# A change to a kernel

A Trainium2 kernel in raw Bass. Each change is traced through the code before it is run; then its result is given, and at the end why.

## The inputs

From the reference program:

~~~python
kernel_name = 'mk_early_fusion_d1_tok_img768_r4_a8b857'
~~~

The reference program's inputs, by name, type and shape:

~~~text
x: float32 [32, 224, 224, 3]
txt: float32 [32, 77, 192]
L0_tok_W: float32 [3840, 192]
L0_tok_b: float32 [192]
L0_attn_ln_w: float32 [192]
L0_attn_w_comp: float32 [192, 128]
L0_attn_w_qkv: float32 [128, 576]
L0_attn_w_reso: float32 [128, 48]
L0_attn_qn_w: float32 [16]
L0_attn_kn_w: float32 [16]
L0_attn_w_outgate: float32 [128, 192]
L0_attn_head_decay: float32 [12]
L0_attn_temperature: float32 [1]
L0_attn_w_proj: float32 [192, 192]
L0_attn_memn_w: float32 [192]
L0_attn_ffn_ln_w: float32 [192]
L0_attn_w1: float32 [192, 512]
L0_attn_w2: float32 [192, 512]
L0_attn_w3: float32 [512, 192]
L0_ffn_router_w: float32 [8, 192]
L0_ffn_w1: float32 [8, 192, 768]
L0_ffn_b1: float32 [8, 768]
L0_ffn_w2: float32 [8, 768, 192]
L0_ffn_b2: float32 [8, 192]
~~~

## The kernel

This version passes the check below. Parts that the changes do not touch are left out, as marked.

~~~python
import concourse.bass as bass
from concourse import mybir
from contextlib import ExitStack
import numpy as np
B, IMG, P16, CIN, D = 32, 224, 16, 3, 192
G = IMG // P16
NPATCH, NTXT = G * G, 77
L = NPATCH + NTXT
CH = 91
NCH = L // CH
H, DH = 12, 16
GR = 3
# ... lines 13 to 16 left out
T = 384
TC = T // 128
# ... lines 19 to 21 left out
ROW = D + 2
# ... lines 23 to 71 left out
class Memory:
    def __init__(self, nc, ctx):
        self.nc, self.ctx = nc, ctx
        self.psum = ctx.enter_context(nc.psum_tensor("psum", [128, 8, 512], f32))
        self.ps = [self.psum[:, k, :] for k in range(8)]
        self.X, self.Y = self.ps[:4], [self.ps[4:6], self.ps[6:8]]
        self.cst = self.sb("cst", [128, CONST.shape[1]])
        self.pad = self.sb("idle_rows", [128, TC, ROW])
        self.base = self.sb("expert_fill", [CH, NCH, E])
        self.table = self.sb("task_table", [1, 2, NTASK], i32)
        self.ld = self.sem("block_weights_loaded")
        self.wcomp, self.wproj = self.sb("w_comp", [KD, 2, LAT]), self.sb("w_proj", [KD, 2, D])
        self.wlat = self.sb("w_latent", [LAT, NQK + NREST])
        self.w12, self.w3 = self.sb("w_12", [KD, 2, 2, HID]), self.sb("w_3", [128, HID // 128, D])
        self.wr = self.sb("w_router", [KD, 2, CW])
        self.lnw = self.sb("norm_weights", [KD, 3, 2])
        self.qkw = self.sb("qk_norm_w", [CH, 2, DH])
        self.temp, self.decay = self.sb("temperature", [CH, 1]), self.sb("decay", [CH, H])
        self.b1, self.ld_b1 = self.sb("expert_b1", [128, E, F // 128]), self.sem("expert_b1_loaded")
        self.h0 = nc.dram_tensor("tokens", (B + 2, L, D), f32, kind="Internal").ap()
        self.xs = nc.dram_tensor("dispatched", (E * CAP + T * (IDLE + 1), ROW), f32, kind="Internal").ap()
    def sb(self, name, shape, dt=f32):
        return self.ctx.enter_context(self.nc.sbuf_tensor(name, shape, dt))
    def sem(self, name):
        return self.ctx.enter_context(self.nc.semaphore(name))
# ... lines 97 to 99 left out
def patches(nc, mem, I):
    NG, HALF, WH = 4, G // 2, IMG * CIN // 2
    with ExitStack() as ctx:
# ... lines 103 to 125 left out
        def _(sp):
# ... lines 127 to 132 left out
            def load(half, rows):
                for g, gy in enumerate(rows):
                    sp.dma_start(xi[half][32 * g:32 * g + 32, :, :],
                                 xr[:, gy, :, half * WH:(half + 1) * WH]).then_inc(ld_x[half], 16)
            def store(half, rows):
                for g, gy in enumerate(rows):
# ... lines 139 to 189 left out
        def _(dve):
# ... lines 191 to 210 left out
            def tile(base, rows, edge, os_wait):
                def copy_out(u):
# ... lines 213 to 216 left out
                    nc.vector.tensor_tensor(os_[half][0:rows, at * D:(at + 1) * D],
                                            Y[(u // 2) % 2][u % 2][0:rows, 0:D],
                                            bias[0:rows, :], ALU.add).then_inc(ob, 1)
                for u in range(U):
                    dve.wait_ge(tp, base + u + 1)
                    nc.vector.tensor_copy(xt[:, u % 2, 1, :].rearrange("p (c r) -> p c r", c=CIN)[:, :, 0:rows],
                                          X[2 * (u % 2) + 1][:, 0:CIN * 128].rearrange("p (c r) -> p c r", c=CIN)[:, :, 0:rows]
# ... lines 224 to 232 left out
        def _(act):
            def tile(base, loads, rows):
                def pack(u):
# ... lines 236 to 238 left out
                    src = xi[half][0:rows, :, at * 48:(at + 1) * 48].rearrange("p y (x c) -> p c y x", c=CIN)
                    nc.scalar.activation(xp[0:rows, u % 2, :].rearrange("p (c y x) -> p c y x", c=CIN, y=P16),
# ... lines 241 to 246 left out
                for u in range(U):
                    act.wait_ge(tp, base + u + 1)
                    nc.scalar.activation(xt[:, u % 2, 0, :].rearrange("p (c r) -> p c r", c=CIN)[:, :, 0:rows],
                                         X[2 * (u % 2)][:, 0:CIN * 128].rearrange("p (c r) -> p c r", c=CIN)[:, :, 0:rows],
# ... lines 251 to 289 left out
        def _(pe):
            pe.wait_ge(ld_c, 16)
            ident = mem.c("ident")
            def transposes(u, base, rows):
                pe.wait_ge(packed, base + u + 1)
                for hh in range(2):
                    for c in range(CIN):
                        src = xp[0:rows, u % 2, (2 * c + hh) * 128:(2 * c + hh + 1) * 128]
                        last = nc.tensor.transpose(X[2 * (u % 2) + hh][:, c * 128:c * 128 + rows], src,
                                                   ident[0:rows, 0:rows])
                last.then_inc(tp, 1)
            def products(u, base, rows, edge):
# ... lines 302 to 305 left out
                parts = [(0, 32, (1, 0)), (32, 64, (0, 1))] if edge else [(0, rows, (0, 0))]
# ... lines 307 to 314 left out
            def tile(base, rows, edge):
                transposes(0, base, rows)
                for u in range(U):
                    if u + 1 < U:
                        transposes(u + 1, base, rows)
                    products(u, base, rows, edge)
# ... lines 321 to 325 left out
def sequences(nc, mem, I, out):
# ... lines 327 to 331 left out
    with ExitStack() as ctx:
# ... lines 333 to 356 left out
        sm = sb("scores", [CH, 2, 4, GR * CH])
# ... lines 358 to 362 left out
        row = sb("rows", [CH, 2, 2, NCH, ROW])
        lg = sb("logits", [CH, NCH, E])
# ... lines 365 to 390 left out
        st_mm, st_d, sc_mm, sc_d, pv_mm = sem("state_mm"), sem("state_masked"), sem("score_mm"), sem("score_masked"), sem("pv_mm")
        ot_a, ot_mm = sem("att_sum_copied"), sem("att_sum_transposed")
# ... lines 393 to 408 left out
        bank = mem.ps
# ... lines 410 to 412 left out
        def waiter(eng, n):
            return lambda s, k=0, per=1: eng.wait_ge(s, n * per + (k + 1))
        class Seq:
            def __init__(self, i, m):
                self.n, self.lane, self.half = i * 2 + m, m % 2, i + m // 2
        none = lambda *stages: None
        def periods(eng, begin, end):
# ... lines 420 to 425 left out
            for m in range(FIRST):
                begin(*at_edge(m))
                end(*at_edge(m))
            begin(*at_edge(FIRST))
            with eng.Fori(0, LOOPS) as i:
                for u in range(FIRST, FIRST + 2):
                    end(*stages(i, u))
                    begin(*stages(i, u + 1))
            end(*at_edge(FIRST + 2 * LOOPS))
            for m in range(FIRST + 2 * LOOPS + 1, B + 4):
                begin(*at_edge(m))
                end(*at_edge(m))
        @block.sync
        def _(sp):
# ... lines 440 to 453 left out
            def period(f, a, b, t, o):
                if b:
                    waiter(sp, b.n)(h_used)
                    sp.dma_start(hb[:, b.lane], mem.h0[bass.ds(b.n + 2, 1), :, :].rearrange(
                        "o (c p) d -> p (o c) d", c=NCH)).then_inc(ld_hb[b.lane], 16)
                if f:
                    waiter(sp, f.n)(xln_done)
                    sp.dma_start(hh[:, f.lane], mem.h0[bass.ds(f.n + 2, 1), :, :].rearrange(
                        "o (c p) d -> p (o c) d", c=NCH)).then_inc(ld_h[f.lane], 16)
                if b:
                    waiter(sp, b.n)(h2_done)
# ... lines 465 to 479 left out
        def _(dve):
# ... lines 481 to 509 left out
            V.tensor_copy(pad_x[:, :, D], c("padid")).then_inc(pad_ready, 1)
            cosc, sinc = [c(k, CH).rearrange("p (c d) -> p c d", c=NCH) for k in ("cos", "sin")]
            s(V.tensor_scalar(qkw[:, :, :], qkw[:, :, :], 9.0 / 64.0, None, ALU.mult))
            for k in range(2):
                wb = qkw[:, k, :].unsqueeze(1).to_broadcast([CH, NCH, DH])
                s(V.tensor_tensor(COS[:, :, k, :], cosc, wb, ALU.mult))
                for half in range(2):
                    o = slice(half * 8, half * 8 + 8)
                    wp = qkw[:, k, 8 - half * 8:16 - half * 8].unsqueeze(1).to_broadcast([CH, NCH, 8])
                    s(V.tensor_tensor(SIN[:, :, k, o], sinc[:, :, o], wp, ALU.mult))
            dve.wait_ge(act_tables, 1)
            s(V.tensor_scalar(decay[:, :], decay[:, :], 0.325, 0.625, ALU.mult, ALU.add))
            s(V.tensor_scalar(decay[:, :], decay[:, :], 1e-5, 0.999, ALU.max, ALU.min))
            dve.sem_inc(tables, 1)
            dve.wait_ge(act_tables, 2 + NCH)
            s(V.tensor_scalar(limit[:, :, :], df[:, :, :], 1e-35, None, ALU.max))
            s(V.reciprocal(limit[:, :, :], limit[:, :, :]))
            s(V.tensor_scalar(limit[:, :, :], limit[:, :, :], 1e-5, None, ALU.mult))
            s(V.tensor_scalar(idf[:, :, :], df[:, :, :], 1e-8, None, ALU.add))
            s(V.reciprocal(idf[:, :, :], idf[:, :, :]))
            s(V.tensor_scalar(decay[:, :], decay[:, :], -1.0, 1.0, ALU.mult, ALU.add))
            s(V.tensor_tensor(idf[:, :, :], idf[:, :, :], decay[:, :].unsqueeze(1).to_broadcast([CH, NCH, H]), ALU.mult))
            s(V.tensor_copy(ve[:, :, :, DH], idf[:, :, :]))
# ... lines 533 to 540 stand in the diff
                        self.k += 1
                    meanwhile()
                    dve.wait_ge(front_step, self.n * FRONT + self.k)
                def gate_argument(self):
                    self.wait(rest_a, NCH - 1, NCH)
                    par = tg[:, :, 0:NPAR].rearrange("p c (h j) -> p c h j", j=4)
                    g = [gt[:, j, :] for j in range(6)]
                    g3 = lambda a: a.rearrange("p (c h) -> p c h", c=NCH)
                    self.link(V.tensor_tensor(g3(g[0]), par[:, :, :, 1], par[:, :, :, 3], ALU.subtract),
                              V.tensor_scalar(g3(g[3]), par[:, :, :, 2], 1.0, None, ALU.add))
                    self.link(V.tensor_tensor(g[1], g[0], g[0], ALU.mult),
                              V.scalar_tensor_tensor(g3(g[3]), par[:, :, :, 0], 1.0, g3(g[3]), ALU.add, ALU.mult))
                    self.link(V.tensor_scalar(g[2], g[1], COS_POLY[7], None, ALU.mult))
                    cosine = lambda p: V.scalar_tensor_tensor(g[2], g[2], COS_POLY[p], g[1], ALU.add, ALU.mult)
                    self.link(cosine(6))
                    self.link(cosine(5))
                    self.link(cosine(4))
                    self.link(cosine(3))
                    self.link(cosine(2))
                    self.link(cosine(1))
                    V.scalar_tensor_tensor(g[2], g[2], COS_POLY[0], g[3], ALU.add, ALU.mult).then_inc(gate_arg, 1)
                def rotate(self, q, half):
                    a, o = [t[:, q * NQK:(q + 1) * NQK].rearrange("p (k h d) -> p k h d", k=2, d=DH) for t in (qa, qd)]
# ... lines 564 to 575 left out
                def head_norm(self, k):
# ... lines 577 to 582 left out
                    dve.wait_ge(front_step, self.n * FRONT + self.k)
# ... lines 584 to 609 left out
                                    ALU.mult).then_inc(qk_rot, 1)
                def gate(self):
                    self.wait(gate_th)
                    self.link(V.tensor_scalar(gt[:, 4, :], gt[:, 4, :], 0.6, 0.5, ALU.mult, ALU.add))
                    self.link(V.tensor_scalar(gt[:, 4, :], gt[:, 4, :], 0.05, 0.95, ALU.max, ALU.min))
                    V.tensor_tensor(gt[:, 5, :], gt[:, 4, :], idf[:, :, :].rearrange("p c h -> p (c h)"),
                                    ALU.mult).then_inc(gate_w, 1)
                def features(self, q):
                    self.wait(qk_exp, q, NCH)
                    hd = lambda t: t[:, q * NQK:(q + 1) * NQK].rearrange("p (h d) -> p h d", d=DH)
                    V.scalar_tensor_tensor(qf[:, q * 2 * H:(q + 1) * 2 * H, 0:DH], hd(qb), 1.0, hd(qa), ALU.min, ALU.add).then_inc(qf_done, 1)
                def end(self):
                    assert self.k == FRONT, self.k
            class Attention:
                def __init__(self, a):
                    self.n, self.lane, self.k, self.wait = a.n, a.lane, 0, waiter(dve, a.n)
                def link(self, ins):
                    ins.then_inc(att_step, 1)
                    self.k += 1
                    dve.wait_ge(att_step, self.n * ATT + self.k)
                def state(self, k):
                    self.wait(st_mm, k, 2)
                    V.tensor_tensor(states[:, k, :, :, 0:VE],
# ... lines 633 to 640 stand in the diff
                                        c("causal", CH).unsqueeze(1).unsqueeze(1).to_broadcast([CH, 2, GR, CH]),
                                        ALU.mult).then_inc(sc_d, 1)
                def sums(self, q, n, k):
                    self.wait(ot_mm, q // 2, 2)
                    o = mem.psum[0:CH, k:k + n, 0:H * 32].rearrange("p c (h e) -> p c h e", e=32)
                    d = dn[:, q:q + n, :]
                    self.link(V.tensor_tensor(d, o[:, :, :, DH], limit[:, q:q + n, :], ALU.max))
                    self.link(V.reciprocal(d, d))
                    return V.tensor_tensor(att[:, self.lane, q:q + n, 0:D].rearrange("p c (h d) -> p c h d", d=DH), o[:, :, :, 0:DH],
                                           d.unsqueeze(3).to_broadcast([CH, n, H, DH]), ALU.mult)
                def end(self):
                    assert self.k == ATT, self.k
            class Back:
                def __init__(self, b):
                    self.n, self.lane, self.wait = b.n, b.lane, waiter(dve, b.n)
                def project(self):
                    self.wait(att_rs)
                    self.wait(pr_mm)
                    for q in range(NCH):
                        last = V.scalar_tensor_tensor(x1[:, q, 0:D], bank[2 + q // 2][0:CH, (q % 2) * D:(q % 2 + 1) * D],
                                                      rr[:, 0, q:q + 1], g2[:, self.lane, q, :], ALU.mult, ALU.mult)
                    last.then_inc(pr_d, 1)
                    self.wait(pr_d)
                    self.wait(xln_done)
                    V.tensor_tensor(x1[:, :, 0:D], x1[:, :, 0:D], xln[:, self.lane], ALU.add).then_inc(x1_done, 1)
                def hidden(self, m):
                    self.wait(f_silu, m, 4)
                    if m == 3:
                        V.scalar_tensor_tensor(th[:, m, :], th[:, m, :], 1.0, bank[FB[m]][:, 0:L], ALU.add, ALU.mult).then_inc(f_half, 1)
                        self.wait(f_half)
                        V.scalar_tensor_tensor(hid[:, m, :], th[:, m, :], 0.5, bank[FB[m] + 1][:, 0:L], ALU.mult, ALU.mult).then_inc(f_d, 1)
                        return
                    V.tensor_tensor(hid[:, m, :], th[:, m, :], bank[FB[m] + 1][:, 0:L], ALU.mult).then_inc(f_d, 1)
                def residual(self):
                    self.wait(h2_free)
                    self.wait(h_used)
                    self.wait(w3_mm)
                    V.tensor_tensor(h2[:, self.lane, 0:3:2, :], hx[:, 0:3:2, :], bank[2][0:CH, 0:2 * D].rearrange("p (c d) -> p c d", c=2), ALU.add)
                    V.tensor_tensor(h2[:, self.lane, 1, :], hx[:, 1, :], bank[3][0:CH, 0:D], ALU.add).then_inc(h2_done, 1)
            class Tail:
                def __init__(self, t):
                    self.n, self.lane, self.k, self.wait = t.n, t.lane, 0, waiter(dve, t.n)
# ... lines 683 to 691 left out
                def norm_out(self):
                    self.wait(rstd2_done)
                    self.wait(row_free)
                    for q in range(NCH):
                        last = V.tensor_scalar(row[:, self.lane, 0, q, 0:D], h2[:, self.lane, q, :], mv[:, 1, q, 0:1], rs[:, 1, q:q + 1],
# ... lines 697 to 711 left out
                    self.link(V.tensor_copy(tf[:, :, :], mi[:, :, 0:2]))
                    self.link(V.tensor_tensor(oh[:, :, :, :], c("expert", CH).unsqueeze(1).unsqueeze(1).to_broadcast([CH, NCH, 2, E]),
                                              tf[:, :, :].unsqueeze(3).to_broadcast([CH, NCH, 2, E]), ALU.is_equal))
                    V.tensor_tensor(ohs[:, :, :], oh[:, :, 0, :], oh[:, :, 1, :], ALU.add).then_inc(oh_done, 1)
                def place(self, ins):
                    ins.then_inc(place_step, 1)
                    self.k += 1
                    dve.wait_ge(place_step, self.n * PLACES + self.k)
                def places(self):
                    self.wait(rk_mm)
                    before = bank[3][0:CH, 0:NCH * E].rearrange("p (c e) -> p c e", c=NCH)
                    total = bank[3][0:CH, 32:32 + NCH * E].rearrange("p (c e) -> p c e", c=NCH)
                    self.place(V.tensor_tensor(base[:, 1, :], base[:, 0, :], total[:, 0, :], ALU.add))
                    self.place(V.tensor_tensor(base[:, 2, :], base[:, 1, :], total[:, 1, :], ALU.add))
                    self.place(V.tensor_tensor(rk[:, :, :], before, base[:, :, :], ALU.add))
                    V.tensor_tensor(base[:, 0, :], base[:, 2, :], total[:, 2, :], ALU.add).then_inc(rk_read, 1)
                    self.place(V.tensor_tensor(rp[:, :, :, :], oh[:, :, :, :], rk[:, :, :].unsqueeze(2).to_broadcast([CH, NCH, 2, E]), ALU.mult))
                    self.place(V.tensor_reduce(de[:, :, :], rp[:, :, :, :], AX.X, ALU.add))
                    V.tensor_copy(di[:, self.lane], de[:, :, :])
                    self.wait(ew_tanh)
                    V.tensor_scalar(row[:, self.lane, 0, :, D + 1], ew[:, 1, :], -0.5, 0.5, ALU.mult, ALU.add)
                    V.tensor_scalar(row[:, self.lane, 1, :, D + 1], ew[:, 1, :], 0.5, 0.5, ALU.mult, ALU.add).then_inc(dest_done, 1)
# ... lines 734 to 744 stand in the diff
                    norm_in(f_)
                if t:
                    t.norm_out()
# ... lines 748 to 754 stand in the diff
                    t.top()
            def period_end(f_, a_, b_, t_, o_):
                f, a = f_ and Front(f_), a_ and Attention(a_)
                b = b_ and Back(b_)
                if a:
                    a.sums(0, 2, 0)
                    a.sums(2, 1, 6).then_inc(att_done, 1)
                    a.end()
                if f:
                    f.head_norm(b)
                    if b:
                        b.hidden(2)
                    for q in range(NCH):
                        f.features(q)
                    if b:
                        b.hidden(3)
                    f.gate_argument()
# ... lines 772 to 782 stand in the diff
            first = lambda name, m=None: c(name, 1)[:, 0:m]
            s(V.tensor_tensor(cnt[:, :], mem.base[0:1, 0, :], first("base", E), ALU.subtract))
            s(V.tensor_copy(tail[:, :], mem.base[0:1, 0, :]))
            s(V.tensor_tensor(cmp_[:, :, :], cnt[:, :].unsqueeze(2).to_broadcast([1, E, RSTEPS]),
                              first("steps", RSTEPS).unsqueeze(1).to_broadcast([1, E, RSTEPS]), ALU.is_gt))
            s(V.tensor_reduce(tiles[:, :], cmp_[:, :, :], AX.X, ALU.add))
            s(V.tensor_tensor(mix[:, :, :], tiles[:, :].unsqueeze(1).to_broadcast([1, E, E]),
                              first("upto", E * E).rearrange("o (a b) -> o a b", a=E), ALU.mult))
            s(V.tensor_reduce(cum[:, :], mix[:, :, :], AX.X, ALU.add))
            task = first("task", NTASK)
            s(V.tensor_tensor(ind[:, :, :], cum[:, :].unsqueeze(1).to_broadcast([1, NTASK, E]),
                              task.unsqueeze(2).to_broadcast([1, NTASK, E]), ALU.is_le))
            s(V.tensor_reduce(ej[:, :], ind[:, :, :], AX.X, ALU.add))
            s(V.tensor_tensor(indt[:, :, :], ind[:, :, :], tiles[:, :].unsqueeze(1).to_broadcast([1, NTASK, E]), ALU.mult))
            s(V.tensor_reduce(bef[:, :], indt[:, :, :], AX.X, ALU.add))
            s(V.tensor_tensor(bef[:, :], task, bef[:, :], ALU.subtract))
            s(V.tensor_scalar(bef[:, :], bef[:, :], float(T), None, ALU.mult))
            s(V.scalar_tensor_tensor(off[:, :], ej[:, :], float(CAP), bef[:, :], ALU.mult, ALU.add))
            s(V.tensor_copy(table[:, 0, :], off[:, :]))
            s(V.tensor_scalar(ej[:, :], ej[:, :], float(E - 1), None, ALU.min))
            s(V.tensor_copy(table[:, 1, :], ej[:, :]))
            dve.sem_inc(table_ready, 1)
        @block.scalar
        def _(act):
# ... lines 807 to 813 left out
            class Front:
                def __init__(self, f):
                    self.lane, self.wait = f.lane, waiter(act, f.n)
# ... lines 817 to 842 left out
                def gate(self):
                    self.wait(gate_arg)
                    A(gt[:, 4, :], gt[:, 2, :], ACT.Tanh, scale=temp[:, :]).then_inc(gate_th, 1)
# ... lines 846 to 855 left out
            class Attention:
                def __init__(self, a):
                    self.wait = waiter(act, a.n)
# ... lines 859 to 861 left out
            class Back:
                def __init__(self, b):
                    self.lane, self.wait = b.lane, waiter(act, b.n)
                def sumsq(self, j, src, ready, done):
                    self.wait(ready)
                    for q in range(NCH):
                        last = A(junk[:, j, q, :], src[:, q, :], ACT.Square, scale=SCALE_MEAN, accum_out=sa[:, j, q:q + 1])
                    last.then_inc(done, 1)
                def norm2(self):
                    self.wait(x1_rs)
                    for q in range(NCH):
                        last = A(xn2[:, q, :], x1[:, q, 0:D], ACT.Copy, scale=rr[:, 1, q:q + 1])
                    last.then_inc(xn2_done, 1)
                def copy_t(self, ready, done, k):
                    self.wait(ready)
                    A(xb[:, :, :], two(k, L), ACT.Copy).then_inc(done, 1)
                def silu(self, m):
                    self.wait(f_mm, m, 4)
                    if m < 3:
                        A(th[:, m, :], bank[FB[m]][:, 0:L], ACT.Silu).then_inc(f_silu, 1)
                    else:
                        A(th[:, m, :], bank[FB[m]][:, 0:L], ACT.Tanh, scale=0.5).then_inc(f_silu, 1)
            class Tail:
                def __init__(self, t):
                    self.lane, self.wait = t.lane, waiter(act, t.n)
                def copy_t(self):
                    self.wait(fl_t)
                    A(xb[:, :, :], two(2, L), ACT.Copy).then_inc(fl_a, 1)
                def row(self):
                    self.wait(flat_done)
                    A(row[:, self.lane, 1, :, 0:D], row[:, self.lane, 0, :, 0:D], ACT.Copy).then_inc(row_copied, 1)
                def top(self):
                    self.wait(top_done)
                    A(ew[:, 1, :], ew[:, 0, :], ACT.Tanh, scale=0.5).then_inc(ew_tanh, 1)
            def period(f_, a_, b_, t_, o_):
                f, a = f_ and Front(f_), a_ and Attention(a_)
                b, t = b_ and Back(b_), t_ and Tail(t_)
                if b:
                    b.sumsq(0, att[:, b.lane], att_done, att_ss)
                    b.copy_t(at_t, at_a, 2)
                if a:
                    a.sums(0)
# ... lines 904 to 910 stand in the diff
                if a:
                    a.sums(1)
                if f:
                    f.norm_out(0, xln[:, f.lane])
                if b:
                    b.norm2()
                if a:
                    a.sums(2)
# ... lines 919 to 924 stand in the diff
                if b:
                    b.copy_t(x2_t, x2_a, 4)
                if f:
                    f.squares()
                    f.qk()
                    f.rest(0, 1, 2)
                if b:
                    for m in range(3):
                        b.silu(m)
                if f:
                    f.features(0, 1, 2)
                if b:
                    b.silu(3)
                if f:
                    f.qk_t(0, 1, 2)
                    f.gate()
                    A(warm[:, :], c("tokno", CH)[:, 0:1], ACT.Silu)
            periods(act, none, period)
        @block.gpsimd
        def _(pool):
            PO = nc.gpsimd
            pool.sem_inc(row_free, 2)
            pool.sem_inc(h2_free, 2)
# ... lines 948 to 951 left out
            def norm(n):
                waiter(pool, n)(var_done)
                PO.tensor_tensor(rs[:, 0, :], ve2[:, 0, :], mhalf[:, 0:2 * NCH], ALU.pow).then_inc(rstd_step, 1)
                waiter(pool, n)(rstd_step)
                PO.tensor_tensor(nb[:, :, :].rearrange("p j q -> p (j q)"), nm[:, :, :].rearrange("p j q -> p (j q)"), rs[:, 0, :],
                                 ALU.mult).then_inc(rstd_done, 1)
            def values(n):
                wait = waiter(pool, n)
                wait(gate_w)
                wait(rest_a, NCH - 1, NCH)
                PO.tensor_tensor(ve[:, :, :, 0:DH], v[:, :, :].rearrange("p c (h d) -> p c h d", d=DH),
                                 gt[:, 5, :].rearrange("p (c h) -> p c h", c=NCH).unsqueeze(3).to_broadcast([CH, NCH, H, DH]),
                                 ALU.mult).then_inc(ve_done, 1)
            def root(n, j, ready, done):
                wait = waiter(pool, n)
                wait(ready)
                PO.tensor_tensor(rr[:, j, :], sa[:, j, :], mhalf[:, 0:NCH], ALU.pow).then_inc(done, 1)
            def rank(t):
                wait = waiter(pool, t.n)
                wait(var2_done)
                PO.tensor_tensor(rs[:, 1, 0:NCH], ve2[:, 1, 0:NCH], mhalf[:, 0:NCH], ALU.pow).then_inc(rstd2_done, 1)
            def numbers(t):
                wait = waiter(pool, t.n)
# ... lines 975 to 978 left out
                for j in range(2):
                    last = PO.tensor_copy(row[:, t.lane, j, :, D], tokno[:, :])
                last.then_inc(rows_numbered, 1)
            def residual(b):
                pool.wait_ge(ld_hb[b.lane], b.half * 16 + 16)
                waiter(pool, b.n)(x1_done)
                PO.tensor_tensor(hx[:, :, :], hb[:, b.lane], x1[:, :, 0:D], ALU.add).then_inc(h_used, 1)
            def scatter(t):
                wait = waiter(pool, t.n)
# ... lines 988 to 991 left out
                for q in range(NCH):
                    for j in range(2):
                        PO.indirect_dma_start(out=mem.xs, out_offset=bass.IndirectOffsetOnAxis(ap=di[:, t.lane, q, j:j + 1], axis=0),
                                              in_=row[:, t.lane, j, q, :], in_offset=None).then_inc(sent[t.lane], 16)
# ... lines 996 to 998 left out
            def period(f, a, b, t, o):
# ... lines 1000 to 1007 left out
                if b:
                    root(b.n, 1, x1_ss, x1_rs)
                    residual(b)
                if o:
                    scatter(o)
                if f:
                    values(f.n)
# ... lines 1015 to 1019 left out
        def _(pe):
# ... lines 1021 to 1034 left out
            class Front:
                def __init__(self, f):
                    self.wait = waiter(pe, f.n)
                def x_t(self):
                    self.wait(xn_done)
                    transpose_rows(xn, xn_t)
                def latent(self):
                    self.wait(xt_done)
                    for kk in range(2):
                        last = MM(bank[2][:, 0:L], wcomp[:, kk, :], xt[:, kk, :], start=(kk == 0), stop=(kk == 1))
                    last.then_inc(lat_mm, 1)
                def qk(self, b):
                    self.wait(lat_done)
                    for q in range(NCH):
                        if b and q == 1:
                            b.wait(x2_a)
                        MM(bank[QK[q]][0:CH, 0:NQK], lat[:, q * CH:(q + 1) * CH], wlat[:, 0:NQK],
                           start=True, stop=True).then_inc(qk_mm, 1)
                def rest(self):
                    for q in range(NCH):
                        MM(bank[REST[q]][0:CH, 0:NREST], lat[:, q * CH:(q + 1) * CH], wlat[:, NQK:],
                           start=True, stop=True).then_inc(rest_mm, 1)
                def qk_t(self, q):
                    self.wait(qf_done, q, NCH)
                    if q == 2:
                        self.wait(tq_a, 0, NCH)
                    for kk in range(2):
                        for g in range(GR):
                            h0 = (q * 2 + kk) * H + 4 * g
                            last = TR(bank[QT[q] + kk][:, g * CH:(g + 1) * CH],
                                      qf[:, h0:h0 + 4, :].rearrange("p h d -> p (h d)"), ident)
                    last.then_inc(tq_mm, 1)
            class Attention:
                def __init__(self, a):
                    self.wait = waiter(pe, a.n)
# ... lines 1070 to 1080 left out
                def scores(self, q):
                    if q == 0:
                        self.wait(tq_a, 2, NCH)
                    for g in range(GR):
                        for r in range(4):
                            if q and g == 0:
                                self.wait(sc_d, 2 * (q - 1) + r // 2, 2 * NCH)
                            product = MM(bank[SC[r]][0:CH, g * CW:(g + 1) * CW], qt[32 * r:32 * r + 32, 1, g, q * CH:(q + 1) * CH],
                                         qt[32 * r:32 * r + 32, 0, g, q * CH:q * CH + CW], start=True, stop=True)
                            if g == GR - 1:
                                product.then_inc(sc_mm, 1)
                def values(self, q):
                    self.wait(sc_d, 2 * q + 1, 2 * NCH)
                    if q < 2:
                        self.wait(st_d, 1, 2)
                    else:
                        self.wait(ot_a, 0, NCH)
                    to = bank[(7, 6, 7)[q]]
                    for g in range(GR):
                        t = slice(g * CH, (g + 1) * CH)
                        if q:
                            MM(to[:, t], states[:, q - 1, g].rearrange("p r e -> p (r e)"), qt[:, 0, g, q * CH:(q + 1) * CH],
                               start=True, stop=False)
                        for r in range(4):
                            last = MM(to[32 * r:32 * r + 32, t], ve[:, q, 4 * g + r, :], sm[:, q % 2, r, t],
# ... lines 1106 to 1111 stand in the diff
                    if q:
                        last.then_inc(ot_mm, 1)
            class Back:
                def __init__(self, b):
                    self.lane, self.wait = b.lane, waiter(pe, b.n)
                def att_t(self):
                    self.wait(att_done)
                    transpose_rows(att[:, self.lane], at_t)
                def project(self):
                    self.wait(at_a)
                    rows_out(wproj, 2, xb, pr_mm)
                def norm2_t(self):
                    self.wait(xn2_done)
                    transpose_rows(xn2, x2_t, 4)
                def up(self, m):
                    if m == 0:
                        self.wait(x2_a)
                    if m == 3:
                        self.wait(f_d, 0, 4)
                    for j in range(2):
                        for kk in range(2):
                            last = MM(bank[FB[m] + j][:, 0:L], w12[:, kk, j, m * 128:(m + 1) * 128], xb[:, kk, :],
                                      start=(kk == 0), stop=(kk == 1))
                    last.then_inc(f_mm, 1)
                def down(self, m):
                    self.wait(f_d, m, 4)
                    for q in range(2):
                        MM(bank[2 + q][0:CH, 0:D], hid[:, m, q * CH:(q + 1) * CH], w3[:, m, :], start=(m == 0), stop=(m == 3))
                def down_last(self):
                    for m in range(4):
                        last = MM(bank[2][0:CH, D:2 * D], hid[:, m, 2 * CH:3 * CH], w3[:, m, :], start=(m == 0), stop=(m == 3))
                    last.then_inc(w3_mm, 1)
            class Tail:
                def __init__(self, t):
                    self.lane, self.wait = t.lane, waiter(pe, t.n)
                def flat_t(self):
                    self.wait(flat_done)
                    transpose_rows(row[:, self.lane, 0], fl_t)
                def logits(self):
                    self.wait(fl_a)
                    for q in range(NCH):
                        for kk in range(2):
                            last = MM(bank[2][0:CH, q * CW:(q + 1) * CW], xb[:, kk, q * CH:(q + 1) * CH], wr[:, kk, :],
                                      start=(kk == 0), stop=(kk == 1))
                    last.then_inc(lg_mm, 1)
                def ranks(self):
                    self.wait(oh_done)
                    src = ohs[:, :, :].rearrange("p c e -> p (c e)")
                    MM(bank[3][0:CH, 0:NCH * E], c("before", CH), src, start=True, stop=True)
                    MM(bank[3][0:CH, 32:32 + NCH * E], c("ones", CH), src, start=True, stop=True).then_inc(rk_mm, 1)
            def period(f_, a_, b_, t_, o_):
                f, a = f_ and Front(f_), a_ and Attention(a_)
# ... lines 1164 to 1175 stand in the diff
                    b.project()
# ... lines 1177 to 1194 stand in the diff
                    if t:
                        t.wait(lg_read)
                    if o:
# ... lines 1198 to 1204 stand in the diff
                    f.latent()
                if b:
                    b.norm2_t()
                if f:
                    f.qk(b)
                    if a:
                        a.wait(att_done)
                    f.rest()
                if b:
                    if f:
                        f.wait(qk_copied, 2, NCH)
                    b.up(0)
                    if f:
                        f.wait(rest_a, 1, NCH)
                    elif a:
                        a.wait(att_done)
                    b.up(1)
                    if f:
                        f.wait(rest_a, 2, NCH)
                    b.up(2)
                    b.down(0)
                    b.up(3)
                    b.down(1)
                if f:
                    f.qk_t(0)
                if b:
                    b.down(2)
                if f:
                    f.qk_t(1)
# ... lines 1234 to 1240 stand in the diff
    NPAIR, LAST = NTASK // 2, NTASK % 2
    NQUAD = NTASK // 4
    assert LAST == 1 and NTASK % 4 == 1
    with ExitStack() as ctx:
        mem.ctx = ctx
        sb, sem, X, Y, c = mem.sb, mem.sem, mem.X, mem.Y, mem.c
        KT = D - 128
        xr = sb("task_rows", [128, 2, TC, KT + ROW])
        w1, w2 = sb("task_w1", [128, 2, 2, F]), sb("task_w2", [128, 2, NM, D])
        b1, b2 = sb("task_b1", [128, 2, NM]), sb("task_b2", [128, 2, D])
        w1s = [sb(f"task_w1_{n}", [128, 2, 2, F], f32r) for n in ("hi", "lo")]
        xts = [sb(f"task_x_t_{n}", [128, 2, T], f32r) for n in ("hi", "lo", "tail")]
        hid = sb("task_hidden", [128, 2, NM, T])
        wt, ids = sb("task_weight", [128, 4, TC]), sb("task_ids", [128, 4, TC], i32)
        ys = sb("task_out", [128, 2, TC, D])
        table = mem.table
        ld_x, ld_1, ld_2 = ([sem(f"{n}{p}") for p in range(2)] for n in ("task_rows_loaded", "task_w1_loaded", "task_w2_loaded"))
        x_free, w1_free, b1_free, w2_free, y_free = (sem("task_rows_free"), sem("w1_free"), sem("b1_free"), sem("w2_free"),
                                                     sem("task_out_free"))
        tr, xt_hi, xt_lo = sem("task_transposed"), sem("task_xt_hi"), sem("task_xt_lo")
        w1_hi, w1_lo = sem("task_w1_hi"), sem("task_w1_lo")
        l1, gelu, l2, y_add, y_done = sem("up_mm"), sem("gelu_done"), sem("down_mm"), sem("bias_added"), sem("task_out_done")
# ... lines 1263 to 1268 left out
        def _(sp):
            def expert_of(j):
                return sp.value_load(table[0:1, 1, bass.ds(j, 1)], min_val=0, max_val=E - 1)
            def load_1(j, p):
# ... lines 1273 to 1275 left out
                rows = mem.xs[bass.ds(row0, T), :].rearrange("(c p) d -> p c d", c=TC)
                sp.dma_start(xr[:, p, :, 0:D], rows[:, :, 0:D]).then_inc(ld_x[p], 16)
                sp.dma_start(xr[:, p, :, D:], rows[:, :, 128:]).then_inc(ld_x[p], 16)
# ... lines 1279 to 1463 left out
~~~

## The check

Each version is built for the chip and then run in the instruction-level simulator with its race detector on. The run must end, and the outputs must be finite and agree with the reference within bounds. A version can fail by a data race, a semaphore race, a deadlock, NaN or inf, wrong values, a read of memory that it has not written, or a refusal by the build. The simulator fills memory that was never written with NaN and refuses most reads of bytes that still belong to an earlier tile. The race detector takes semaphore waits and drains, with what follows from them, as order. Queue order serves between TensorE's matmuls and transposes, except in the row-tile case below; on another engine it does not order a compute instruction's write after an earlier compute instruction's read, whatever the distance. It also counts as data races, when nothing orders them, two engines on one PSUM bank and 32-partition quadrant, reads included; two matmuls from different row tiles of one tiling mode into one bank and quadrant; and two Pool instructions in which different Q7 cores both read or both write the same 16 partitions, the cores being counted from each operand's start partition. A wait on an engine's compute instruction covers its earlier compute instructions. Most reads of SBUF or PSUM bytes last written under another tensor's name are refused, padding included.

## Change 1, to the kernel above

~~~diff
--- before.py
+++ after.py
@@ -533,8 +533,8 @@
             dve.sem_inc(tables, 1)
             FRONT, ATT, TAIL, PLACES = 26, 4, 6, 5
             class Front:
-                def __init__(self, f):
-                    self.n, self.lane, self.k, self.wait = f.n, f.lane, 0, waiter(dve, f.n)
+                def __init__(self, f, k=0):
+                    self.n, self.lane, self.k, self.wait = f.n, f.lane, k, waiter(dve, f.n)
                 def link(self, *instructions, meanwhile=lambda: None):
                     for ins in instructions:
                         ins.then_inc(front_step, 1)
@@ -633,8 +633,8 @@
                                     bank[6 + k][:, 0:GR * 128].rearrange("p (g r e) -> p g r e", g=GR, r=4)[:, :, :, 0:VE],
                                     c("headblock").rearrange("p (r e) -> p r e", r=4).unsqueeze(1).to_broadcast([128, GR, 4, VE]),
                                     ALU.mult).then_inc(st_d, 1)
-                def scores(self, q):
-                    for r in range(0, 4, 2):
+                def scores(self, q, *rows):
+                    for r in rows:
                         self.wait(sc_mm, 4 * q + r + 1, 4 * NCH)
                         V.tensor_tensor(sm[:, q % 2, r:r + 2, :].rearrange("p r (g t) -> p r g t", g=GR),
                                         mem.psum[0:CH, SC[r]:SC[r] + 2, 0:GR * CW].rearrange("p r (g t) -> p r g t", g=GR)[:, :, :, 0:CH],
@@ -734,11 +734,18 @@
             def period_begin(f_, a_, b_, t_, o_):
                 a, b, t, o = a_ and Attention(a_), b_ and Back(b_), t_ and Tail(t_), o_ and Tail(o_)
                 if a:
-                    a.scores(0)
+                    a.scores(0, 0)
+                    gated = Front(a_, FRONT - 2)
+                    gated.gate()
+                    gated.end()
+                    a.scores(0, 2)
+                if t:
+                    Back(t_).residual()
+                if a:
+                    a.scores(1, 0, 2)
                 if t:
                     t.norm_in()
                 if a:
-                    a.scores(1)
                     a.state(0)
                     a.state(1)
                 if f_:
@@ -748,7 +755,7 @@
                 if b:
                     b.project()
                 if a:
-                    a.scores(2)
+                    a.scores(2, 0, 2)
                 if o:
                     o.places()
                 if t:
@@ -772,11 +779,6 @@
                 elif b:
                     for m in range(4):
                         b.hidden(m)
-                if b:
-                    b.residual()
-                if f:
-                    f.gate()
-                    f.end()
             dve.wait_ge(cleared, 3)
             periods(dve, period_begin, period_end)
             dve.wait_ge(rk_read, B)
@@ -904,7 +906,6 @@
                 if f:
                     f.norm_out(1, xn)
                 if t:
-                    t.row()
                     t.copy_t()
                 if b:
                     b.sumsq(1, x1, x1_done, x1_ss)
@@ -919,6 +920,7 @@
                 if f:
                     f.x_t()
                 if t:
+                    t.row()
                     t.top()
                 if f:
                     f.latent()
@@ -1106,6 +1108,8 @@
                                       start=(q == 0), stop=True)
                     last.then_inc(pv_mm, 1)
                 def sums_t(self, q):
+                    if q == 0:
+                        self.wait(sc_d, 4, 2 * NCH)
                     self.wait(ot_a, q, NCH)
                     for g in range(GR):
                         last = TR(bank[(0, 1, 6)[q]][0:CH, g * 128:(g + 1) * 128], ot[:, q, g * CH:(g + 1) * CH], mem.c("ident"))
@@ -1164,12 +1168,15 @@
                 b, t, o = b_ and Back(b_), t_ and Tail(t_), o_ and Tail(o_)
                 if a:
                     a.scores(0)
+                if t:
+                    Back(t_).down_last()
+                if a:
+                    a.scores(1)
                 if b:
                     if t:
                         t.wait(h2_done)
                     b.att_t()
                 if a:
-                    a.scores(1)
                     a.state(0)
                     a.state(1)
                 if b:
@@ -1177,18 +1184,20 @@
                 if a:
                     a.values(0)
                     a.scores(2)
+                if a:
+                    a.values(1)
                 if t:
                     if b:
                         b.wait(pr_d)
                     t.flat_t()
                 if a:
-                    a.values(1)
-                if t:
-                    t.logits()
+                    a.sums_t(0)
                 if o:
                     if t:
                         t.wait(fl_a)
                     o.ranks()
+                if t:
+                    t.logits()
                 if a:
                     a.values(2)
                 if f:
@@ -1198,7 +1207,6 @@
                         o.wait(rk_read)
                     f.x_t()
                 if a:
-                    a.sums_t(0)
                     a.sums_t(1)
                     a.sums_t(2)
                 if f:
@@ -1234,7 +1242,6 @@
                     f.qk_t(2)
                 if b:
                     b.down(3)
-                    b.down_last()
             periods(pe, none, period)
 def experts(nc, mem, I, out):
     NM = F // 128
~~~

### Trace

1. Hunks in order.
- `Front.__init__` takes `k=0`, the start of the `front_step` count.
- DVE `scores(q, *rows)`: rows are chosen by the caller (`sc_mm`, `sc_d`, `sm`, SC banks).
- `period_begin`: scores(0,0), gate of the `a` sequence, scores(0,2), `Back(t_).residual()`, scores(1), then `norm_in`; scores(2) gets explicit rows.
- `period_end`: `residual`, `gate` and `end` go.
- ACT: `t.row()` moves from before `copy_t` to after `f.x_t()`.
- PE: `sums_t(0)` gains `sc_d` index 4. `down_last` moves to the next period (bank 2), scores(1) goes before `att_t`, values(1) before `flat_t`, sums_t(0) before `ranks`, and `ranks` before `logits`.

2. Which sequence do the moved calls serve? The drain periods up to `B + 3` and the five stages give f=m, a=m-1, b=m-2, t=m-3, o=m-4. `residual` for sequence 0 was at the end of period 2 and is now at the start of period 3, where t=0. For B-1 it is at the start of period B+2. The gate for sequence 0 is in begin(1), and for B-1 in begin(B). Each sequence gets exactly one call.

3. `front_step`: `gate` makes two links. `Front(a_, FRONT - 2)` starts at 24, waits n*26+25 and n*26+26, and `end` asserts 26. The other 24 links for n come in period_end(n). The new Front links of n+1 come in `norm_in(f_)` or later, after the gate in begin(n+1). The count stays monotonic.

4. Does the late gate lock an engine? The gate needs `gate_th`; ACT issues it at the end of its period m-1 after `gate_arg`, which DVE gave at the end of period m-1. DVE first needs `sc_mm` 2, from PE scores(0), which needs `tq_a` 2, from ACT `qk_t` ahead of its gate. Pool `values(f.n)` of period m-1 now waits into begin(m), but DVE needs no later pool work before `gate_w`. PE scores(1) at r=2 needs `sc_d` 1, given after the gate. No cycle here.

5. gt hazards. gt[4] is rewritten by ACT only after the next `gate_arg`, which follows the DVE reads. gt[5] is rewritten one gate later; DVE has by then waited `st_mm` for the previous sequence, whose matmuls consume `ve` from pool. gt[0..3] are rewritten by the next `gate_argument`, after DVE waited `gate_th`, which covers ACT's read of gt[2] and, through `gate_arg`, DVE's own. `ve` is written after `gate_w`, later than before, and the previous `pv_mm` readers were already covered by DVE's `ot_mm` wait.

6. `down_last` in the next period. It reads `hid[:, m, 2*CH:3*CH]`; the preceding `down(3)` waited `f_d` 3. Its `start` clears the bits of bank 2, but the groups in columns 0:192 ended with `down(3)`; data stay. Columns 192:384 are disjoint. Does scores(0), issued between, hit bank 2 or 3? In the before-code `att_t` (banks 2 and 3, as `copy_t(at_t, at_a, 2)` shows) followed scores(0) with no `sc_d` wait, so the score pairs avoid those banks. The next writer of `hid` is `hidden(0)`, in a period_end after DVE waited `w3_mm`.

7. `residual` at its new place: `w3_mm` comes from PE after scores(0) only, so no cycle. `h_used` for t was given by pool in period m-1, ahead of `values`. `hx` is rewritten by pool after `x1_done` of b, from `project`, which DVE issues after this residual; the wait on it covers the read. `x1` is rewritten by `project` after the `h_used` wait. SP waits `h2_done` for b until begin(m+1), but its two loads were issued before that wait, so DVE does not starve.

8. Does anyone overwrite banks 2 and 3 before residual reads them? With b and t, `t.wait(h2_done)` stands before `att_t`. In period B+2 there is t but no b: `flat_t` then waits `flat_done`, from DVE work on h2 after residual. Closed.

9. Residual then `norm_in` on h2, same engine: the wait in `norm_in` is left out. In the before-code at m=B+1 end, residual ran with no f gate behind it, and begin(B+2) had no `a`, so `norm_in` came directly after. A read-after-write there needed its own wait. The distance is no shorter now. Old reads of h2[lane] by `norm_out` are covered by later waits on DVE's own `pr_d` or link semaphores.

10. PE sums_t(0) writes bank 0 before values(2), which used to supply `sc_d` 5. The new wait is `sc_d` index 4, value 6n+5: q=2, rows 0 and 1 masked, so `SC[0]:SC[0]+2` has been read. SC is left out; step 6 and the states in 6 and 7 leave the pairs {0,1} and {4,5}. If SC[0] is 0 the wait is exact; the printed lines do not settle the order. sums_t(1) on bank 1 still follows values(2) with `sc_d` 5. Deadlock? DVE scores(2) needs `project` (`pr_mm`, before on PE) and the PE scores(2), also before. `ot_a` 0 needs `pv_mm` 0, before as well, and ACT does `a.sums(0)` ahead of `t.copy_t`. Nothing writes bank 0 between sums_t(0) and DVE's read: ranks 3, logits 2, values(2) 7, `x_t` default bank 2; `rest` waits `att_done`.

11. values(1) earlier: bank 6, `sc_d` 3 and `st_d` 1 are both asked for; `sc_d` 3 was already met by scores(2). values(2) on bank 7 waits `ot_a` 0. `sm` half 0 is rewritten after `sc_mm` of q=2, behind values(0) on PE.

12. ranks before logits: both follow `fl_a`, so ACT's read of banks 2 and 3 is done. `oh_done` of o came in the previous period. DVE does `o.places()` before `t.top()`, the same order. In period B+3 there is no t; `oh_done` of o then came from DVE after the previous `places`, covering its bank-3 reads. `logits` reads `xb` before `norm2_t`, so `b.copy_t(x2_t...)` still waits behind it.

13. ACT `t.row()` later: it needs `flat_done`, and its source and target stay until `row_free`. It now follows `norm2`, which needs pool's `root(b.n, 1, ...)`. A pool wait on `row_copied` before that root would lock. `numbers` has lines left out; its printed work writes column D only, disjoint from 0:D. The printed user of the copy is `scatter`, one period later. Nothing printed makes the cycle.

14. Edge SC reuse: scores(0) of the next period relied on `f_d` and `tq_a`; `down(3)` still waits `f_d` 3, so moving `down_last` loses nothing.

15. Weighing: no certain fault was found. The riskiest access is sums_t(0) into bank 0, closed by `self.wait(sc_d, 4, 2 * NCH)` provided the first score pair is banks 0 and 1; next is the `row_copied` delay. The forecast is a pass.

Verdict before the run: it passes the check (chance of passing: 83 in 100).

### Result

The version passed the check.

## Why change 1 passed

A near version failed with a data race:

~~~text
PsumBankConflict: PSUM bank conflict (core 0): PE WRITE(psum) and the earlier DVE READ(psum) both use PSUM bank 0, partitions 0-31, and nothing orders them: the earlier instruction is DVE instruction #222 and engine PE is only synchronized with DVE instructions through #212.
Prior Instruction I-1664 : DVE TensorTensor wait:S[score_mm]>=10 out=[dt.float32@scores_set:[[2184, 91], [1, 546]]] in=[dt.float32@psum_set:[[4096, 91], [512, 2], [96, 3], [1, 91]], dt.float32@cst_set+128:[[748, 91], [0, 2], [0, 3], [1, 91]]] op=AluOpType.mult  update:S[score_masked]++1
[cut]
~~~

From that version to this one:

~~~diff
--- before.py
+++ after.py
@@ -907,5 +907,4 @@
                     f.norm_out(1, xn)
                 if t:
-                    t.row()
                     t.copy_t()
                 if b:
@@ -922,4 +921,5 @@
                     f.x_t()
                 if t:
+                    t.row()
                     t.top()
                 if f:
@@ -1109,4 +1109,6 @@
                     last.then_inc(pv_mm, 1)
                 def sums_t(self, q):
+                    if q == 0:
+                        self.wait(sc_d, 4, 2 * NCH)
                     self.wait(ot_a, q, NCH)
                     for g in range(GR):
~~~

The tightest new spot is PE bank 0. `a.sums_t(0)` now runs before `a.values(2)`, whose `self.wait(sc_d, 2 * q + 1, 2 * NCH)` used to show that both q=2 score pairs had been masked. `sums_t(0)` writes bank 0 (`(0, 1, 6)[q]`). Its `ot_a` wait follows ACT's copy of the first values product and says nothing about DVE's q=2 reads.

The near version, without the added wait, failed there. The message's DVE read waits `S[score_mm]>=10`, which is 4·2+0+1+1 for sequence 0: `scores(2)`, r=0. Its PSUM operand has no offset and spans two banks of 512, so banks 0 and 1. The printed part does not name the PE writer, but the repair points to `sums_t(0)`. In the period where sequence 0 is at attention there is no `t`, so the moved `t.row()` does not run and only the added wait differs. A writer before `sums_t(0)` would not be covered by that wait, and one after `values(2)` was already covered. PE was synchronized through DVE #212, likely the `st_d` increment that `values(1)` waits for, while the read is #222.

`self.wait(sc_d, 4, 2 * NCH)` asks for 6n+5, the fifth mask increment, which is exactly that read. `sums_t(1)` on bank 1 still follows `values(2)`. The deciding rule, two engines on one bank and quadrant unordered, is in the message and the check, and the Trainium skill's PSUM page describes it as a hardware error. The other difference, `t.row()` moved later on ACT, does not touch this pair.

The trace in hindsight. The forecast was right. Step 10 decided it: it found the lost cover of `values(2)` and computed 6n+5 correctly. Step 10 left open whether `SC[0]` is bank 0; the near version's message settles it, since the r=0 read starts at the PSUM base. Its list of later bank-0 writers also rested on left-out lines, the default bank of `transpose_rows` and `QK`. Step 13's doubt about an unseen `row_copied` wait is settled for the simulator by the run ending. Steps 3, 9 and 14 also leaned on left-out lines (`norm_in`, `FB`) and are settled only by the pass.

To carry over. When a PE write to a PSUM bank is moved ahead of another PE call, list the waits that call supplied, and check that a remaining wait still covers the last DVE read of that bank; here an explicit wait on its exact count does.
